# A change to a kernel

A Trainium2 kernel in raw Bass. Each change is traced through the code before it is run; then its result is given, and at the end why.

## The inputs

From the reference program:

~~~python
kernel_name = 'mk_xattn_ffn_d2_seqx_r8_f35d84'
~~~

The reference program's inputs, by name, type and shape:

~~~text
x: float32 [32, 128, 128]
ctx_1024: float32 [32, 77, 128]
L0_xattn_Wq: float32 [128, 128]
L0_xattn_bq: float32 [128]
L0_xattn_Wk: float32 [128, 128]
L0_xattn_bk: float32 [128]
L0_xattn_Wv: float32 [128, 128]
L0_xattn_bv: float32 [128]
L0_xattn_Wo: float32 [128, 128]
L0_xattn_bo: float32 [128]
L0_ffn_Wg: float32 [128, 16]
L0_ffn_w1: float32 [16, 128, 512]
L0_ffn_w2: float32 [16, 512, 128]
L1_ffn_W_up: float32 [512, 128]
L1_ffn_W_down: float32 [128, 512]
L1_ffn_W_q: float32 [512, 128]
L1_ffn_keys: float32 [4, 64, 2, 64]
L1_ffn_down_embed: float32 [512, 128]
L1_ffn_up_embed: float32 [512, 128]
~~~

## The kernel

This version passes the check below. Parts that the changes do not touch are left out, as marked.

~~~python
from contextlib import ExitStack
import numpy as np
import concourse.bass as bass
from concourse import mybir
F32 = mybir.dt.float32
BF16 = mybir.dt.bfloat16
U32 = mybir.dt.uint32
ALU = mybir.AluOpType
ACT = mybir.ActivationFunctionType
AXX = mybir.AxisListType.X
P = 128
D = 128
NT = 32
BT = 4
TT = 2 * BT
NB = NT // BT
NI = NB // 2
TK = 77
HEADS_A = 16
DH = D // HEADS_A
KJ = TK // HEADS_A
KA = KJ * HEADS_A
NE = 16
CAP = NT * P // NE
# ... lines 25 to 27 left out
HP = 4
NK = 64
# ... lines 30 to 37 left out
EPS = 1e-5
MASKED = -1e30
DUMP = NT * P
class Steps:
    def __init__(self, eng, sem):
        self.eng, self.sem, self.n = eng, sem, 0
    def turn(self):
        self.eng.sem_clear(self.sem)
        self.n = 0
    def mark(self, ins):
        ins.then_inc(self.sem, 1)
        self.n += 1
        return self.n
    def need(self, n):
        self.eng.wait_ge(self.sem, n)
    def __call__(self, ins):
        self.need(self.mark(ins))
def program(nc, a):
    with ExitStack() as ctx:
        def sb(name, shape, dt=F32):
            return ctx.enter_context(nc.sbuf_tensor(f"{name}_sb", shape, dt))
        def sem(name):
            return ctx.enter_context(nc.semaphore(name))
        bank = [ctx.enter_context(nc.psum_tensor(f"bank{n}", [P, 512], F32)) for n in range(8)]
        two = range(2)
        x_all = sb("x_all", [P, NT, D])
        ctx_nat = sb("ctx_nat", [TK, NT, D])
        ctx_t = sb("ctx_t", [P, NT, TK])
        ident = sb("ident", [P, P])
        head_mask = sb("head_mask", [P, KA])
        before = sb("before", [P, P], BF16)
        ones_bf = sb("ones_bf", [P, P], BF16)
        causal = sb("causal", [P, TK])
# ... lines 71 to 77 stand in the diff
        vv = [arena[:, p, :].rearrange("p (h w) -> p h w", h=HP) for p in two]
        pp = [arena[:, 2 + p, :].rearrange("p (h w) -> p h w", h=HP) for p in two]
        zeros = arena[:, 2, 0:1024]
        he = [arena[:, 0, p * FC * CAP:(p + 1) * FC * CAP].rearrange("p (c s) -> p c s", c=FC) for p in two]
        xe = [arena[:, 1, b * CAP:(b + 1) * CAP].rearrange("p (s d) -> p s d", s=2) for b in range(NBUF)]
        xe_t = [arena[:, 1, (NBUF + p) * CAP:(NBUF + p + 1) * CAP] for p in two]
        ye = [arena[:, 1, (NBUF + 2 + p) * CAP:(NBUF + 3 + p) * CAP].rearrange("p (s d) -> p s d", s=2) for p in two]
        xh_t = [arena[:, 3, p * BT * P:(p + 1) * BT * P].rearrange("p (b t) -> p b t", b=BT) for p in two]
        wq = sb("wq", [P, D])
        wk_t = sb("wk_t", [P, D])
        wv_t = sb("wv_t", [P, D])
        wo_t = sb("wo_t", [P, D])
# ... lines 90 to 99 stand in the diff
        up_e = sb("up_e", [P, FC, D])
        wq1 = sb("wq1", [P, HP, D])
        keys1 = sb("keys1", [P, HP, NK])
# ... lines 103 to 107 left out
        mv, mv2 = sb("mv", [P, TT, 2]), sb("mv2", [P, TT, 2])
        ve, rstd, nb, ve2, rstd2, nb2 = (sb(n, [P, TT]) for n in "ve rstd nb ve2 rstd2 nb2".split())
        xn = [sb(f"xn{p}", [P, BT, D]) for p in two]
        xn_t = [sb(f"xn_t{p}", [P, BT, P]) for p in two]
# ... lines 112 to 122 stand in the diff
        lexp = sb("lexp", [P, TT, NE])
        lsum = sb("lsum", [P, TT])
        e_less = sb("e_less", [P, TT])
        onehot = sb("onehot", [P, TT, NE], BF16)
        oh_sums = sb("oh_sums", [P, BT, NE], BF16)
        carry = sb("carry", [P, NE], BF16)
        place = sb("place", [P, TT, NE])
        loc = sb("loc", [P, TT])
        valid = sb("valid", [P, TT])
        row_f = sb("row_f", [P, TT])
        scatter_row = [sb(f"scatter_row{n}", [P, TT], U32) for n in two]
        w1 = [sb(f"w1_{b}", [P, F]) for b in range(NBUF)]
        w2 = [sb(f"w2_{b}", [P, FC, D]) for b in range(NBUF)]
        made_row = sb("made_row", [P, NT], U32)
        yg = [sb(f"yg{p}", [P, BT, D]) for p in two]
# ... lines 138 to 141 left out
        cbias, cscale, cve2, cve3, crstd, cnb = ([sb(f"{n}{p}", [P, BT]) for p in two] for n in "cbias cscale cve2 cve3 crstd cnb".split())
        cbn2, cbn3 = ([sb(f"{n}{p}", [P, BT, 6]) for p in two] for n in "cbn2 cbn3".split())
        cmv2, cmv3 = ([sb(f"{n}{p}", [P, BT, 2]) for p in two] for n in "cmv2 cmv3".split())
# ... lines 145 to 150 left out
        made_x = picked_all[:, :, :].rearrange("p o w -> p (o w)")[:, 0:NT * D].rearrange("p (n d) -> p n d", n=NT)
# ... lines 152 to 159 left out
        wts_kv, wts_a, wts_d, wts_z, ctx_in = map(sem, "wts_kv wts_a wts_d wts_z ctx_in".split())
        held = sem("held")
        consts, pool_steps, dve_steps, act_steps = sem("consts"), sem("pool_steps"), sem("dve_steps"), sem("act_steps")
        x_in = [sem(f"x_in{p}") for p in two]
        zeroed = sem("zeroed")
# ... lines 165 to 174 stand in the diff
        xet_mm, xet_ready, h_mm, h_lo, h_hi, y_mm, y_ready = map(sem, "xet_mm xet_ready h_mm h_lo h_hi y_mm y_ready".split())
        y_out = [sem(f"y_out{p}") for p in two]
        made_row_ready = sem("made_row_ready")
        gathered = [sem(f"gathered{n}") for n in range(NB)]
        cc_mm, cc_ready = sem("cc_mm"), sem("cc_ready")
        (x2_ready, cstat2_ready, crstd2_ready, cstat3_ready, crstd3_ready, cxnt_mm, cxnt_ready, csc_mm, cmax_ready, cbias_ready, cexp_ready, cpt_mm,
         cpt_ready, co_mm, x3_ready, croot3_ready) = map(sem, (
            "x2_ready cstat2_ready crstd2_ready cstat3_ready crstd3_ready cxnt_mm cxnt_ready csc_mm cmax_ready cbias_ready cexp_ready cpt_mm "
            "cpt_ready co_mm x3_ready croot3_ready").split())
        (down_mm, xt3_mm, xt3_ready, cxh_ready, sim_mm, sim_ready, score_mm, up_mm, h1_ready, near_ready, vv_ready,
         best_ready, own_ready, bexp_ready, norm_ready, pp_ready, picked_ready, weighed, silu_ready, tail_ready, wt_mm,
         out_mm, x4_ready) = map(sem, (
            "down_mm xt3_mm xt3_ready cxh_ready sim_mm sim_ready score_mm up_mm h1_ready near_ready vv_ready "
            "best_ready own_ready bexp_ready norm_ready pp_ready picked_ready weighed silu_ready tail_ready wt_mm "
            "out_mm x4_ready").split())
        xt_in = [sem(f"xt_in{p}") for p in two]
        wt_ready = [sem(f"wt_ready{p}") for p in two]
# ... lines 192 to 197 left out
        stored = [sem(f"stored{p}") for p in two]
# ... lines 199 to 215 left out
        def _(sp):
# ... lines 217 to 227 left out
            sp.dma_start(keys1[:, :, :], a["keys"]).then_inc(wts_z, 16)
# ... lines 229 to 236 left out
            for n in two:
                for p in two:
                    sp.wait_ge(scattered[n][p], 16 * BT * (NI // 2))
# ... lines 240 to 244 left out
            def experts(i, more):
                for b in range(NBUF):
# ... lines 247 to 252 left out
                    if more:
# ... lines 254 to 256 left out
            with sp.Fori(0, NE // NBUF - 1) as i:
                experts(i, True)
            experts(NE // NBUF - 1, False)
# ... lines 260 to 282 left out
        def _(pool):
            step = Steps(pool, pool_steps)
            step(pool.memset(ident[:, :], 0.0))
            step(pool.affine_select(out=ident[:, :], in_=ident[:, :], compare_op=ALU.not_equal, fill=1.0, base=0,
                                    pattern=[[-1, P]], channel_multiplier=1))
            hm = head_mask[:, :].rearrange("p (j h) -> p j h", j=KJ)
            step(pool.memset(head_mask[:, :], 1.0))
            step(pool.affine_select(out=hm, in_=hm, compare_op=ALU.is_ge, fill=0.0, base=0,
# ... lines 291 to 297 stand in the diff
            pool.nop().then_inc(consts, 1)
            step(pool.memset(before[:, :], 1.0))
            step(pool.affine_select(out=before[:, :], in_=before[:, :], compare_op=ALU.is_ge, fill=0.0, base=-1,
# ... lines 301 to 303 left out
            step(pool.affine_select(out=causal[:, :], in_=causal[:, :], compare_op=ALU.is_ge, fill=MASKED, base=0,
                                    pattern=[[-1, TK]], channel_multiplier=1))
            step(pool.iota(expert_less[:, :], [[1, NE]], -NE, 0, True))
# ... lines 307 to 326 stand in the diff
                pool.wait_ge(oh_ready, i + 1)
                step(pool.tensor_tensor(oh_sums[:, :, :], onehot[:, 0:BT, :], onehot[:, BT:TT, :], ALU.add))
                step(pool.tensor_tensor(oh_sums[:, 0:2, :], oh_sums[:, 0:2, :], oh_sums[:, 2:4, :], ALU.add))
                step(pool.tensor_tensor(oh_sums[:, 0, :], oh_sums[:, 0, :], oh_sums[:, 1, :], ALU.add))
                pool.wait_ge(loc_mm, i + 1)
# ... lines 332 to 341 stand in the diff
                step(pool.tensor_tensor(row_f[:, :], row_f[:, :], dump_row[:, tiles], ALU.add))
                if i >= 2:
                    for p in two:
                        pool.wait_ge(scattered[i % 2][p], 16 * BT * (i // 2))
                pool.tensor_copy(scatter_row[i % 2][:, :], row_f[:, :]).then_inc(rows_ready, 1)
            def scatters(i, p):
                pool.wait_ge(xh_ready, 2 * i + p + 1)
                hold(pool, rows_ready, i + 1)
                for t in range(BT):
# ... lines 351 to 371 stand in the diff
                for n in range(g * BT, g * BT + BT):
                    pool.indirect_dma_start(out=made_x[:, n, :], out_offset=None, in_=a["made"],
                                            in_offset=bass.IndirectOffsetOnAxis(ap=made_row[:, n:n + 1], axis=0)
                                            ).then_inc(gathered[g], 16)
            def biases3(g):
# ... lines 377 to 380 left out
                step(pool.tensor_tensor(cnb[p][:, :], cmv3[p][:, :, 0], crstd[p][:, :], ALU.mult))
                pool.tensor_scalar(cnb[p][:, :], cnb[p][:, :], -1.0, None, ALU.mult).then_inc(crstd3_ready, 1)
            for p in two:
                pool.wait_ge(y_out[p], 16 + 16 * (NE // 2))
# ... lines 385 to 393 left out
            def sums(i, p):
                pool.wait_ge(near_ready, 2 * i + p + 1)
                pool.tensor_tensor(vv[p][:, 0:HP - 1, 0:DENSE].rearrange("p h (i j) -> p h i j", i=XI),
                                   near[p][:, 0:HP - 1, 2 * TOP:3 * TOP].unsqueeze(3).broadcast_to([P, HP - 1, XI, NK]),
                                   sim_y[p][:, :, :].unsqueeze(2).broadcast_to([P, HP - 1, XI, NK]),
                                   ALU.add).then_inc(vv_ready, 1)
            def weigh(i, p):
                pool.wait_ge(pp_ready, 2 * i + p + 1)
                pool.wait_ge(picked_ready, 1 + 2 * i + p + 1)
                pool.tensor_tensor(pp[p][:, :, :], pp[p][:, :, :], picked[p][:, :, :], ALU.mult).then_inc(weighed, 1)
# ... lines 404 to 409 left out
        def _(act):
            begin(act, (*wt_ready, xet_ready, h1_ready))
            for t, name in ((wk_t, "wk_t"), (wv_t, "wv_t")):
                act.dma_start(t[:, :], a[name]).then_inc(wts_kv, 16)
            for t, src in ((bk[:, :], a["bk"].rearrange("(e o) -> e o", o=1)), (bv[:, :], a["bv"].rearrange("(e o) -> e o", o=1))):
# ... lines 415 to 421 stand in the diff
            def normalise(first, dst, scale, bias, done):
                for t in range(BT):
# ... lines 424 to 431 stand in the diff
            def tokens_out(i, p):
                act.wait_ge(xnt_mm, 2 * i + p + 1)
                if i:
                    act.wait_ge(sc_mm, 2 * (i - 1) + p + 1)
                copy(xnt_ready, xn_t[p][:, :, :], bank[2 + p][:, :].rearrange("p (b t) -> p b t", b=BT))
            def keys_out(i, p):
# ... lines 438 to 440 left out
                copy(g_ready, gk[p][:, :, :], bank[p][:, 0:BT * KA].rearrange("p (b k) -> p b k", b=BT))
            def exps(i, p):
                act.wait_ge(shift_ready, 2 * i + p + 1)
                act.activation(attn[p][:, :, :], attn[p][:, :, :], ACT.Exp, scale=DH ** -0.5).then_inc(exp_ready, 1)
            def probabilities_out(i, p):
# ... lines 446 to 452 stand in the diff
                    act.wait_ge(lg_mm, 2 * (i - 1) + p + 1)
                copy(xht_ready, xh_t[p], bank[6][:, :].rearrange("p (b t) -> p b t", b=BT))
            def slot_rows(i, p):
                act.wait_ge(rstd2_ready, i + 1)
                if i >= 2:
                    act.wait_ge(scattered[i % 2][p], 16 * BT * (i // 2))
                normalise(i * TT + p * BT, rows_of[i % 2][p], rstd2[:, p * BT:p * BT + BT], nb2[:, p * BT:p * BT + BT], xh_ready)
            def choice_exps(i):
                act.wait_ge(lshift_ready, i + 1)
                act.activation(lexp[:, :, :], lexp[:, :, :], ACT.Exp).then_inc(lexp_ready, 1)
            def turn(i, j, more):
                exps(i, 0)
                if j is not None:
# ... lines 466 to 471 stand in the diff
                    normalised(i + 1, 0)
                    normalised(i + 1, 1)
                attended_out(i, 1)
                if j is not None:
                    choice_exps(j)
# ... lines 477 to 490 stand in the diff
                turn(i, i - 1 if i else None, i + 1 < NI)
            slot_rows(NI - 1, 1)
            choice_exps(NI - 1)
            for n, (lo, hi) in enumerate(pieces):
                act.wait_ge(cc_mm, n + 1)
                copy(cc_ready, ctx_row[:, lo:hi], bank[(0, 2, 3, 4, 6)[n]][:, 0:hi - lo])
            with act.Fori(0, NE // NBUF) as i:
                def slots_out(b):
                    act.wait_ge(h_mm, 1 + NBUF * i + max(b - 1, 0))
                    act.wait_ge(xet_mm, 1 + NBUF * i + b + 1)
                    copy(xet_ready, xe_t[b % 2][:, :], bank[b % 2][:, 0:CAP])
# ... lines 502 to 511 left out
                        slots_out(b + 2)
            def tokens_out(g):
                act.wait_ge(cxnt_mm, g + 1)
# ... lines 515 to 521 stand in the diff
                step(act.activation(cve2[p][:, :], cmv2[p][:, :, 1], ACT.Ln, bias=eps_d[:, 0:1], scale=float(D)))
                if g >= 2:
                    act.wait_ge(cbias_ready, g - 1)
                act.activation(cscale[p][:, :], cve2[p][:, :], ACT.Exp, scale=-0.5).then_inc(crstd2_ready, 1)
            def roots3(g):
                p = g % 2
                act.wait_ge(cstat3_ready, g + 1)
                step(act.activation(cve3[p][:, :], cmv3[p][:, :, 1], ACT.Ln, bias=eps1[:, 0:1]))
                if g >= 2:
                    act.wait_ge(crstd3_ready, g - 1)
                act.activation(crstd[p][:, :], cve3[p][:, :], ACT.Exp, scale=-0.5).then_inc(croot3_ready, 1)
            def exps(g):
# ... lines 534 to 538 left out
                for t in range(BT):
                    ins = act.activation(sc[p][:, t, :], sc[p][:, t, :], ACT.Exp, bias=cbias[p][:, t:t + 1],
                                         scale=cscale[p][:, t:t + 1], accum_out=csum[p][:, t:t + 1])
                ins.then_inc(cexp_ready, 1)
            def probabilities_out(g):
# ... lines 544 to 546 left out
                copy(cpt_ready, p_t[g % 2][:, :, :], bank[4 * (g % 2) + 2][0:TK, :].rearrange("p (b t) -> p b t", b=BT))
# ... lines 548 to 552 left out
            def last_tokens_out(g):
                act.wait_ge(xt3_mm, g + 1)
                copy(xt3_ready, x3_t[:, g * BT:g * BT + BT, :],
                     bank[4 * (g % 2) + 3][:, :].rearrange("p (b t) -> p b t", b=BT))
            act.preload_act_table_set("natural_log_exp_and_others")
            tokens_out(0)
            roots2(0)
# ... lines 560 to 588 left out
            def best_exps(i):
                for p in two:
                    act.wait_ge(best_ready, 1 + 2 * i + p + 1)
                    act.activation(bexp[p][:, :, :], best[p][:, :, :], ACT.Exp).then_inc(bexp_ready, 1)
            def exps(i, p):
# ... lines 594 to 598 left out
                act.activation(pp[p][:, :, :], vv[p][:, :, :], ACT.Exp).then_inc(pp_ready, 1)
# ... lines 600 to 608 left out
            def turn(i, j, more):
# ... lines 610 to 616 left out
                if more:
# ... lines 618 to 621 left out
                if more:
# ... lines 623 to 639 left out
        def _(pe):
            begin(pe, (xet_mm, h_mm, y_mm, up_mm))
            pe.wait_ge(consts, 1)
            def tile(i, p, t):
                return x_all[:, i * TT + p * BT + t, :]
            def keys_values(i, p):
                blk = slice(i * TT + p * BT, i * TT + p * BT + BT)
# ... lines 647 to 649 left out
                kv = bank[p][:, :].rearrange("p (v b k) -> p v b k", v=2, b=BT)
                pe.matmul(kv[:, 0], wk_t[:, :], ctx_t[:, blk, 0:KA], start=True, stop=True)
                pe.matmul(kv[:, 1], wv_t[:, :], ctx_t[:, blk, 0:KA], start=True, stop=True).then_inc(kv_mm, 1)
# ... lines 653 to 664 stand in the diff
                if i:
                    pe.wait_ge(shift_ready, 2 * (i - 1) + p + 1)
                for t in range(BT):
                    ins = pe.transpose(bank[2 + p][:, t * P:(t + 1) * P], xn[p][:, t, :], ident[:, :])
                ins.then_inc(xnt_mm, 1)
# ... lines 670 to 695 stand in the diff
                    pe.wait_ge(xht_ready, 2 * i + p)
                for t in range(BT):
                    ins = pe.transpose(bank[6][:, t * P:(t + 1) * P], tile(i, p, t), ident[:, :])
# ... lines 699 to 705 stand in the diff
                    ins = pe.matmul(bank[7][:, (p * BT + t) * NE:(p * BT + t + 1) * NE], xh_t[p][:, t, :], wg_c[:, :],
                                    start=True, stop=True)
                ins.then_inc(lg_mm, 1)
            def places(i):
                o = bank[7][:, 256:256 + TT * NE]
                pe.wait_ge(oh_ready, i + 1)
                pe.matmul(o, before[:, :], onehot[:, :, :], start=True, stop=False)
                for t in range(TT - 1):
                    left = TT - 1 - t
                    pe.matmul(o[:, (t + 1) * NE:].rearrange("p (b e) -> p b e", b=left), ones_bf[:, :],
                              onehot[:, t:t + 1, :].broadcast_to([P, left, NE]), start=False, stop=False)
                if i:
                    pe.wait_ge(carry_ready, i)
                pe.matmul(o.rearrange("p (b e) -> p b e", b=TT), ones_bf[:, :],
                          carry[:, :].unsqueeze(1).broadcast_to([P, TT, NE]), start=False, stop=True).then_inc(loc_mm, 1)
# ... lines 721 to 723 left out
            pe.wait_ge(consts, 2)
            pe.wait_ge(wts_a, 16 * 5)
            pe.matmul(bank[7][:, 0:NE], centre[:, :], wg[:, :], start=True, stop=True).then_inc(wg_mm, 1)
# ... lines 727 to 730 left out
            def turn(i, j, more):
# ... lines 732 to 739 left out
                if more:
# ... lines 741 to 773 left out
            pe.wait_ge(loc_read, NI)
# ... lines 775 to 807 left out
            pe.wait_ge(y_ready, 1 + NE)
# ... lines 809 to 868 left out
            def keys(i):
# ... lines 870 to 902 left out
            def turn(i, j, more):
# ... lines 904 to 906 left out
                if more:
                    keys(i + 1)
# ... lines 909 to 911 left out
                for p in two:
                    down(i, p)
                    if more:
# ... lines 915 to 917 left out
            keys(FIRST)
# ... lines 919 to 928 left out
            for p in two:
                back(NT // 2 - 1, p, more=False)
# ... lines 931 to 933 left out
        def _(dve):
            begin(dve, (y_ready, x4_ready, best_ready, picked_ready))
            step = Steps(dve, dve_steps)
            def own_tile(i, p, t):
                return x_all[:, i * TT + p * BT + t, :]
            def own_statistics(i, p, bn, mv, done):
# ... lines 940 to 942 left out
                for t in range(BT):
                    ins = dve.bn_aggr(mv[:, p * BT + t, :], bn[:, p * BT + t, :])
# ... lines 945 to 951 stand in the diff
                dve.wait_ge(kv_mm, 2 * i + p + 1)
                if i:
# ... lines 954 to 956 left out
                for v, (dst, bias, done) in enumerate(((km, bk, km_ready), (vm, bv, vm_ready))):
                    dve.scalar_tensor_tensor(out=dst[p][:, :, :], in0=kv[:, v], scalar=bias[:, 0:1],
                                             in1=head_mask[:, :].unsqueeze(1).broadcast_to([P, BT, KA]),
                                             op0=ALU.add, op1=ALU.mult).then_inc(done, 1)
            def values(i, p):
# ... lines 962 to 970 stand in the diff
                if i:
                    dve.wait_ge(at_mm, 2 * (i - 1) + p + 1)
                s = bank[2 + p][:, 0:BT * KA].rearrange("p (b j h) -> p b j h", b=BT, j=KJ)
                m = smax[p][:, :].rearrange("p (b h) -> p b h", b=BT)
                step(dve.tensor_reduce(m, s.rearrange("p b j h -> p b h j"), AXX, ALU.max))
                dve.tensor_tensor(attn[p][:, :, :].rearrange("p b (j h) -> p b j h", j=KJ), s,
                                  m.unsqueeze(2).broadcast_to([P, BT, KJ, HEADS_A]), ALU.subtract).then_inc(shift_ready, 1)
            def divide(i, p):
                dve.wait_ge(exp_ready, 2 * i + p + 1)
                s = attn[p][:, :, :].rearrange("p b (j h) -> p b j h", j=KJ)
                m = ssum[p][:, :].rearrange("p (b h) -> p b h", b=BT)
                step(dve.tensor_reduce(m, s.rearrange("p b j h -> p b h j"), AXX, ALU.add))
                step(dve.reciprocal(ssum[p][:, :], ssum[p][:, :]))
                dve.tensor_tensor(s, s, m.unsqueeze(2).broadcast_to([P, BT, KJ, HEADS_A]), ALU.mult).then_inc(attn_ready, 1)
            def add_attention(i, p):
                blk = x_all[:, i * TT + p * BT:i * TT + p * BT + BT, :]
                dve.wait_ge(o_mm, 2 * i + p + 1)
                dve.tensor_tensor(blk, blk, bank[4 + p][:, :].rearrange("p (b d) -> p b d", b=BT), ALU.add).then_inc(x1_ready, 1)
            def statistics2(i, p):
                if i:
                    dve.wait_ge(rstd2_ready, i)
                hold(dve, x1_ready, 2 * i + p + 1)
                own_statistics(i, p, bn2, mv2, stat2_ready)
            def choices(i):
                lg = bank[7][:, 0:TT * NE].rearrange("p (b e) -> p b e", b=TT)
                numbers = expert_less[:, :].unsqueeze(1).broadcast_to([P, TT, NE])
                dve.wait_ge(lg_mm, 2 * i + 2)
                if i:
                    dve.wait_ge(carry_ready, i)
                    dve.wait_ge(rows_ready, i)
                step(dve.tensor_reduce(lmax[:, :], lg, AXX, ALU.max))
                step(dve.tensor_tensor(logit[:, :, :], lg, lmax[:, :].unsqueeze(2).broadcast_to([P, TT, NE]), ALU.subtract))
                step(dve.scalar_tensor_tensor(out=place[:, :, :], in0=logit[:, :, :], scalar=0.0, in1=numbers,
                                              op0=ALU.is_ge, op1=ALU.mult))
                step(dve.tensor_reduce(e_less[:, :], place[:, :, :], AXX, ALU.min))
# ... lines 1006 to 1012 stand in the diff
                                  ALU.mult).then_inc(lshift_ready, 1)
            def locations(i):
                dve.wait_ge(loc_mm, i + 1)
                dve.wait_ge(oh_ready, i + 1)
                if i:
                    dve.wait_ge(rows_ready, i)
                dve.tensor_tensor(place[:, :, :], onehot[:, :, :],
                                  bank[7][:, 256:256 + TT * NE].rearrange("p (b e) -> p b e", b=TT),
                                  ALU.mult).then_inc(loc_read, 1)
                dve.wait_ge(loc_read, i + 1)
                dve.tensor_reduce(loc[:, :], place[:, :, :], AXX, ALU.add).then_inc(loc_ready, 1)
            def gates(i):
                dve.wait_ge(lexp_ready, i + 1)
                step(dve.tensor_reduce(lsum[:, :], lexp[:, :, :], AXX, ALU.add))
                step(dve.reciprocal(lsum[:, :], lsum[:, :]))
                dve.wait_ge(rows_ready, i + 1)
                step(dve.tensor_tensor(gate[:, i * TT:i * TT + TT], lsum[:, :], valid[:, :], ALU.mult))
            def turn(i, j, more):
# ... lines 1031 to 1036 left out
                if more:
                    statistics1(i + 1, 0)
# ... lines 1039 to 1042 left out
                if more:
                    keys_values(i + 1, 0)
                add_attention(i, 1)
                if more:
                    keys_values(i + 1, 1)
                statistics2(i, 1)
                if i + 2 < NI:
                    statistics1(i + 2, 1)
# ... lines 1051 to 1065 stand in the diff
            statistics1(1, 1)
# ... lines 1067 to 1072 stand in the diff
                made = bank[1 + 4 * r][:, 0:HP * NK].rearrange("p (c k) -> p c k", c=HP)
                dve.tensor_copy(put[:, 0:2, 0:NK - XI], made[:, 0:2, XI:NK])
                dve.tensor_copy(put[:, 0:2, NK - XI:NK], made[:, 0:2, 0:XI])
                dve.tensor_copy(put[:, 2:4], made[:, 2:4]).then_inc(z_ready, 1)
            gates(NI - 1)
            with dve.Fori(0, NE // NBUF) as i:
# ... lines 1079 to 1083 left out
                def rows_out(b):
                    dve.wait_ge(y_mm, 1 + NBUF * i + b + 1)
                    dve.wait_ge(y_out[b % 2], 16 + 32 * i + 16 * (b // 2))
                    dve.tensor_copy(ye[b % 2][:, :, :], bank[6 + b % 2][:, 0:CAP].rearrange("p (s d) -> p s d", s=2)
# ... lines 1088 to 1097 left out
            def combine(g):
                dve.wait_ge(gathered[g], 16 * BT)
                for n in range(g * BT, g * BT + BT):
                    ins = dve.scalar_tensor_tensor(out=tile(n), in0=made_x[:, n, :], scalar=gate[:, n:n + 1],
                                                   in1=tile(n), op0=ALU.mult, op1=ALU.add)
                ins.then_inc(x2_ready, 1)
            def statistics(g, bn, mv, done):
# ... lines 1105 to 1108 left out
                for t in range(BT):
                    ins = dve.bn_aggr(mv[p][:, t, :], bn[p][:, t, :])
                ins.then_inc(done, 1)
# ... lines 1112 to 1121 left out
            def maximum(g):
# ... lines 1123 to 1128 left out
                dve.tensor_reduce(cmax[p][:, :], sc[p][:, :, :], AXX, ALU.max, negate=True).then_inc(cmax_ready, 1)
            def biases(g):
# ... lines 1131 to 1133 left out
                dve.tensor_tensor(cbias[p][:, :], cmax[p][:, :], cscale[p][:, :], ALU.mult).then_inc(cbias_ready, 1)
# ... lines 1135 to 1182 left out
            def own_sums(i, p):
                dve.wait_ge(near_ready, 2 * i + p + 1)
                dve.tensor_tensor(vv[p][:, HP - 1, 0:DENSE].rearrange("p (i j) -> p i j", i=XI),
                                  near[p][:, HP - 1, 2 * TOP:3 * TOP].unsqueeze(2).broadcast_to([P, XI, NK]),
                                  sims(p)[:, 1, HP - 1, :].unsqueeze(1).broadcast_to([P, XI, NK]),
                                  ALU.add).then_inc(own_ready, 1)
# ... lines 1189 to 1220 left out
            def result(j, p):
                dve.wait_ge(out_mm, 2 * j + p + 1)
                xs = x_all[:, bass.ds(2 * j + p, 1), :].rearrange("p o d -> p (o d)")
                dve.tensor_tensor(xs, xs, bank[4 * p + 3][:, 0:D], ALU.add).then_inc(x4_ready, 1)
# ... lines 1225 to 1258 left out
def kernel(**inputs):
# ... lines 1260 to 1262 left out
    keys = i["L1_ffn_keys"].transpose(2, 0, 3, 1)
    keys = keys.reshape(2, HP // 2, 2 * NK, NK).reshape(HP, P, NK).transpose(1, 0, 2)
# ... lines 1265 to 1280 left out
~~~

## The check

Each version is built for the chip and then run in the instruction-level simulator with its race detector on. The run must end, and the outputs must be finite and agree with the reference within bounds. A version can fail by a data race, a semaphore race, a deadlock, NaN or inf, wrong values, a read of memory that it has not written, or a refusal by the build. The simulator fills memory that was never written with NaN and refuses most reads of bytes that still belong to an earlier tile.

## Change 1, to the kernel above

~~~diff
--- before.py
+++ after.py
@@ -71,7 +71,6 @@
         expert_less = sb("expert_less", [P, NE])
         centre = sb("centre", [P, P])
         dump_row = sb("dump_row", [P, NT])
-        minus_half = sb("minus_half", [P, TT])
         eps1 = sb("eps1", [P, 1])
         eps_d = sb("eps_d", [P, 1])
         arena = sb("arena", [P, 4, HP * WIDE])
@@ -90,10 +89,11 @@
         bq = sb("bq", [P, 1])
         bk = sb("bk", [P, 1])
         bv = sb("bv", [P, 1])
-        bo_rows = sb("bo_rows", [KA, D])
+        bo_rows = sb("bo_rows", [P, D])
         wg = sb("wg", [P, NE])
         wg_c = sb("wg_c", [P, NE])
-        bq_rows = sb("bq_rows", [P, P])
+        wq_c = sb("wq_c", [P, D])
+        wq_sum = sb("wq_sum", [P, 1])
         w_up_t = sb("w_up_t", [P, F])
         w_down_t = sb("w_down_t", [P, FC, D])
         down_t = sb("down_t", [P, PE_N])
@@ -112,11 +112,11 @@
         km = [sb(f"km{p}", [P, BT, KA]) for p in two]
         vm = [sb(f"vm{p}", [P, BT, KA]) for p in two]
         gk = [sb(f"gk{p}", [P, BT, KA]) for p in two]
-        uv = [sb(f"uv{p}", [KA, BT, D]) for p in two]
+        uv = [sb(f"uv{p}", [P, BT // 2, D]) for p in two]
         smax = [sb(f"smax{p}", [P, BT * HEADS_A]) for p in two]
         ssum = [sb(f"ssum{p}", [P, BT * HEADS_A]) for p in two]
         attn = [sb(f"attn{p}", [P, BT, KA]) for p in two]
-        attn_t = [sb(f"attn_t{p}", [KA, BT, P]) for p in two]
+        attn_t = [sb(f"attn_t{p}", [P, BT // 2, P]) for p in two]
         xh = [sb(f"xh{p}", [P, BT, D]) for p in two]
         logit = sb("logit", [P, TT, NE])
         lmax = sb("lmax", [P, TT])
@@ -165,10 +165,10 @@
         z_mm, z_ready = sem("z_mm"), sem("z_ready")
         (stat1_ready, rstd1_ready, stat2_ready, rstd2_ready, xn_ready, xnt_mm, xnt_ready, kv_mm, km_ready, vm_ready, g_mm, g_ready, u_mm, u_ready,
          sc_mm, shift_ready, exp_ready, attn_ready, at_mm, at_ready, o_mm, x1_ready, xh_ready, xht_mm, xht_ready,
-         lg_mm, lshift_ready, lexp_ready, oh_ready, carry_ready, loc_mm, loc_read, loc_ready, rows_ready, wg_mm, wg_ready) = map(sem, (
+         lg_mm, lshift_ready, lexp_ready, oh_ready, carry_ready, loc_mm, loc_read, loc_ready, rows_ready, wg_mm, wg_ready, wq_ready, root1_ready, root2_ready, o_even) = map(sem, (
             "stat1_ready rstd1_ready stat2_ready rstd2_ready xn_ready xnt_mm xnt_ready kv_mm km_ready vm_ready g_mm g_ready u_mm u_ready "
             "sc_mm shift_ready exp_ready attn_ready at_mm at_ready o_mm x1_ready xh_ready xht_mm xht_ready "
-            "lg_mm lshift_ready lexp_ready oh_ready carry_ready loc_mm loc_read loc_ready rows_ready wg_mm wg_ready").split())
+            "lg_mm lshift_ready lexp_ready oh_ready carry_ready loc_mm loc_read loc_ready rows_ready wg_mm wg_ready wq_ready root1_ready root2_ready o_even").split())
         scattered = [[sem(f"scattered{n}{p}") for p in two] for n in two]
         w_in = [sem(f"w_in{b}") for b in range(NBUF)]
         xe_in = [sem(f"xe_in{b}") for b in range(NBUF)]
@@ -291,7 +291,6 @@
                                     pattern=[[0, KJ], [-DH, HEADS_A]], channel_multiplier=1))
             step(pool.affine_select(out=hm, in_=hm, compare_op=ALU.is_ge, fill=0.0, base=DH - 1,
                                     pattern=[[0, KJ], [DH, HEADS_A]], channel_multiplier=-1))
-            step(pool.memset(minus_half[:, :], -0.5))
             step(pool.memset(eps1[:, :], EPS))
             step(pool.memset(eps_d[:, :], EPS * D))
             step(pool.tensor_scalar(centre[:, :], ident[:, :], -1.0 / D, None, ALU.add))
@@ -307,20 +306,21 @@
             step(pool.iota(dump_row[:, :], [[P, NT]], DUMP, 1, True))
             step(pool.memset(carry[:, :], 0.0))
             pool.nop().then_inc(consts, 1)
-            def roots1(i):
-                pool.wait_ge(stat1_ready, 2 * i + 2)
+            def biases1(i):
+                pool.wait_ge(root1_ready, i + 2)
                 if i:
                     pool.wait_ge(xn_ready, 2 * i)
-                step(pool.tensor_scalar(ve[:, :], mv[:, :, 1], EPS, None, ALU.add))
-                step(pool.tensor_tensor(rstd[:, :], ve[:, :], minus_half[:, :], ALU.pow))
                 step(pool.tensor_tensor(nb[:, :], mv[:, :, 0], rstd[:, :], ALU.mult))
-                pool.tensor_scalar(nb[:, :], nb[:, :], -1.0, None, ALU.mult).then_inc(rstd1_ready, 1)
-            def roots2(i):
-                pool.wait_ge(stat2_ready, 2 * i + 2)
+                pool.tensor_scalar(nb[:, :], nb[:, :], -1.0, 1.0, ALU.mult, ALU.add).then_inc(rstd1_ready, 1)
+            def first_biases1(p):
+                tiles = slice(p * BT, p * BT + BT)
+                pool.wait_ge(root1_ready, p + 1)
+                step(pool.tensor_tensor(nb[:, tiles], mv[:, tiles, 0], rstd[:, tiles], ALU.mult))
+                pool.tensor_scalar(nb[:, tiles], nb[:, tiles], -1.0, 1.0, ALU.mult, ALU.add).then_inc(rstd1_ready, 1)
+            def biases2(i):
+                pool.wait_ge(root2_ready, i + 1)
                 if i:
                     pool.wait_ge(xh_ready, 2 * i)
-                step(pool.tensor_scalar(ve2[:, :], mv2[:, :, 1], EPS, None, ALU.add))
-                step(pool.tensor_tensor(rstd2[:, :], ve2[:, :], minus_half[:, :], ALU.pow))
                 step(pool.tensor_tensor(nb2[:, :], mv2[:, :, 0], rstd2[:, :], ALU.mult))
                 pool.tensor_scalar(nb2[:, :], nb2[:, :], -1.0, None, ALU.mult).then_inc(rstd2_ready, 1)
             def counts(i):
@@ -332,10 +332,11 @@
                 pool.tensor_tensor(carry[:, :], carry[:, :], oh_sums[:, 0, :], ALU.add).then_inc(carry_ready, 1)
             def rows(i):
                 tiles = slice(i * TT, i * TT + TT)
+                pool.wait_ge(oh_ready, i + 1)
+                step(pool.tensor_scalar(row_f[:, :], e_less[:, :], float(CAP), float(NE * CAP), ALU.mult, ALU.add))
                 pool.wait_ge(loc_ready, i + 1)
                 pool.tensor_scalar(valid[:, :], loc[:, :], float(CAP), None, ALU.is_lt)
                 step(pool.tensor_scalar(loc[:, :], loc[:, :], float(CAP - 1), None, ALU.min))
-                step(pool.tensor_scalar(row_f[:, :], e_less[:, :], float(CAP), float(NE * CAP), ALU.mult, ALU.add))
                 step(pool.tensor_tensor(gather_row[:, tiles], row_f[:, :], loc[:, :], ALU.add))
                 step(pool.tensor_tensor(row_f[:, :], gather_row[:, tiles], dump_row[:, tiles], ALU.subtract))
                 step(pool.tensor_tensor(row_f[:, :], row_f[:, :], valid[:, :], ALU.mult))
@@ -351,21 +352,23 @@
                     pool.indirect_dma_start(out=a["slots"], out_offset=bass.IndirectOffsetOnAxis(
                         ap=scatter_row[i % 2][:, p * BT + t:p * BT + t + 1], axis=0), in_=rows_of[i % 2][p][:, t, :], in_offset=None
                     ).then_inc(scattered[i % 2][p], 16)
-            roots1(0)
+            first_biases1(0)
             step(pool.memset(zeros, 0.0))
+            first_biases1(1)
             for n in range(4):
                 pool.dma_start(a["slots"][n * 1024:(n + 1) * 1024, :].rearrange("(p r) d -> p (r d)", p=P),
                                zeros).then_inc(zeroed, 16)
-            roots1(1)
+            biases1(1)
             for i in range(NI):
-                roots2(i)
-                counts(i)
+                biases2(i)
+                if i + 1 < NI:
+                    counts(i)
                 rows(i)
                 if i == 0:
                     pool.wait_ge(zeroed, 64)
                 scatters(i, 0)
                 if i + 2 < NI:
-                    roots1(i + 2)
+                    biases1(i + 2)
                 scatters(i, 1)
             pool.tensor_copy(made_row[:, :], gather_row[:, :]).then_inc(made_row_ready, 1)
             def gathers(g):
@@ -415,7 +418,7 @@
                 act.dma_start(t, src).then_inc(wts_kv, 16)
             for t, src in ((wq[:, :], a["wq"]), (wo_t[:, :], a["wo_t"]), (bq[:, :], a["bq"].rearrange("(e o) -> e o", o=1)),
                            (wg[:, :], a["wg"]),
-                           (bo_rows[:, :], a["bo"].rearrange("(o e) -> o e", o=1).broadcast_to([KA, D]))):
+                           (bo_rows[:, :], a["bo"].rearrange("(o e) -> o e", o=1).broadcast_to([P, D]))):
                 act.dma_start(t, src).then_inc(wts_a, 16)
             def copy(done, dst, src):
                 act.activation(dst, src, ACT.Copy).then_inc(done, 1)
@@ -424,8 +427,27 @@
                     ins = act.activation(dst[:, t, :], x_all[:, first + t, :], ACT.Identity,
                                          bias=bias[:, t:t + 1], scale=scale[:, t:t + 1])
                 ins.then_inc(done, 1)
+            step = Steps(act, act_steps)
+            def root(dst, var, bias):
+                step(act.activation(dst, var, ACT.Ln, bias=bias[:, 0:1]))
+                return act.activation(dst, dst, ACT.Exp, scale=-0.5)
+            def roots1(i):
+                act.wait_ge(stat1_ready, 2 * i + 2)
+                if i > 1:
+                    act.wait_ge(rstd1_ready, i + 1)
+                root(rstd[:, :], mv[:, :, 1], eps1).then_inc(root1_ready, 1)
+            def first_roots1(p):
+                act.wait_ge(stat1_ready, p + 1)
+                tiles = slice(p * BT, p * BT + BT)
+                root(rstd[:, tiles], mv[:, tiles, 1], eps1).then_inc(root1_ready, 1)
+            def roots2(i):
+                act.wait_ge(stat2_ready, 2 * i + 2)
+                if i:
+                    act.wait_ge(rstd2_ready, i)
+                    act.wait_ge(lshift_ready, i)
+                root(rstd2[:, :], mv2[:, :, 1], eps1).then_inc(root2_ready, 1)
             def normalised(i, p):
-                act.wait_ge(rstd1_ready, i + 1)
+                act.wait_ge(rstd1_ready, i + 2 if i else p + 1)
                 if i:
                     act.wait_ge(xnt_mm, 2 * (i - 1) + p + 1)
                 normalise(i * TT + p * BT, xn[p], rstd[:, p * BT:p * BT + BT], nb[:, p * BT:p * BT + BT], xn_ready)
@@ -446,7 +468,7 @@
                 act.wait_ge(at_mm, 2 * i + p + 1)
                 if i:
                     act.wait_ge(o_mm, 2 * (i - 1) + p + 1)
-                copy(at_ready, attn_t[p][:, :, :], bank[4 + p][0:KA, :].rearrange("p (b t) -> p b t", b=BT))
+                copy(at_ready, attn_t[p][:, :, :], bank[4 + p][:, 0:BT // 2 * P].rearrange("p (b t) -> p b t", b=BT // 2))
             def attended_out(i, p):
                 act.wait_ge(xht_mm, 2 * i + p + 1)
                 if i:
@@ -466,6 +488,8 @@
                     slot_rows(j, 1)
                 probabilities_out(i, 0)
                 exps(i, 1)
+                if more:
+                    roots1(i + 1)
                 probabilities_out(i, 1)
                 attended_out(i, 0)
                 if more:
@@ -477,14 +501,20 @@
                 if more:
                     keys_out(i + 1, 0)
                     tokens_out(i + 1, 0)
+                roots2(i)
+                if more:
                     keys_out(i + 1, 1)
                 slot_rows(i, 0)
                 if more:
                     tokens_out(i + 1, 1)
+            act.preload_act_table_set("natural_log_exp_and_others")
+            act.wait_ge(consts, 1)
+            first_roots1(0)
             normalised(0, 0)
-            normalised(0, 1)
+            first_roots1(1)
             keys_out(0, 0)
             tokens_out(0, 0)
+            normalised(0, 1)
             keys_out(0, 1)
             tokens_out(0, 1)
             for i in range(NI):
@@ -515,7 +545,6 @@
                 if g >= 2:
                     act.wait_ge(csc_mm, g - 1)
                 copy(cxnt_ready, xn_t[g % 2][:, :, :], bank[4 * (g % 2)][:, :].rearrange("p (b t) -> p b t", b=BT))
-            step = Steps(act, act_steps)
             def roots2(g):
                 p = g % 2
                 act.wait_ge(cstat2_ready, g + 1)
@@ -653,12 +682,14 @@
             def projected_keys(i, p):
                 pe.wait_ge(km_ready, 2 * i + p + 1)
                 pe.wait_ge(vm_ready, 2 * i + p + 1)
-                pe.matmul(bank[p][:, 0:BT * KA], wq[:, :], km[p][:, :, :].rearrange("p b k -> p (b k)"),
+                pe.wait_ge(wq_ready, 1)
+                pe.matmul(bank[p][:, 0:BT * KA], wq_c[:, :], km[p][:, :, :].rearrange("p b k -> p (b k)"),
                           start=True, stop=True).then_inc(g_mm, 1)
             def values(i, p):
                 pe.wait_ge(g_ready, 2 * i + p + 1)
-                for t in range(BT):
-                    ins = pe.matmul(bank[p][0:KA, t * D:(t + 1) * D], vm[p][:, t, :], wo_t[:, :], start=True, stop=True)
+                for u in range(BT // 2):
+                    ins = pe.matmul(bank[p][:, u * D:(u + 1) * D], vm[p][:, 2 * u:2 * u + 2, :].rearrange("p b k -> p (b k)"),
+                                    wo_t[:, :], start=True, stop=True)
                 ins.then_inc(u_mm, 1)
             def tokens_t(i, p):
                 pe.wait_ge(xn_ready, 2 * i + p + 1)
@@ -670,26 +701,30 @@
             def scores(i, p):
                 pe.wait_ge(xnt_ready, 2 * i + p + 1)
                 pe.wait_ge(g_ready, 2 * i + p + 1)
-                pe.wait_ge(wg_ready, 1)
-                pe.matmul(bank[2 + p][:, 0:BT * KA], bq_rows[:, :], km[p][:, :, :].rearrange("p b k -> p (b k)"),
-                          start=True, stop=False)
                 for t in range(BT):
                     ins = pe.matmul(bank[2 + p][:, t * KA:(t + 1) * KA], xn_t[p][:, t, :], gk[p][:, t, :],
-                                    start=False, stop=t == BT - 1)
+                                    start=True, stop=True)
                 ins.then_inc(sc_mm, 1)
             def probabilities_t(i, p):
                 pe.wait_ge(attn_ready, 2 * i + p + 1)
                 if i:
                     pe.wait_ge(x1_ready, 2 * (i - 1) + p + 1)
-                for t in range(BT):
-                    ins = pe.transpose(bank[4 + p][0:KA, t * P:(t + 1) * P], attn[p][:, t, :], ident[:, :])
+                for u in range(BT // 2):
+                    ins = pe.transpose(bank[4 + p][:, u * P:(u + 1) * P],
+                                       attn[p][:, 2 * u:2 * u + 2, :].rearrange("p b k -> p (b k)"), ident[:, :])
                 ins.then_inc(at_mm, 1)
             def attention(i, p):
                 pe.wait_ge(at_ready, 2 * i + p + 1)
                 pe.wait_ge(u_ready, 2 * i + p + 1)
-                for t in range(BT):
-                    ins = pe.matmul(bank[4 + p][:, t * D:(t + 1) * D], attn_t[p][:, t, :], uv[p][:, t, :], start=True, stop=True)
-                ins.then_inc(o_mm, 1)
+                for odd, done in ((0, o_even), (1, o_mm)):
+                    if odd:
+                        pe.wait_ge(o_even, 2 * i + p + 1)
+                    keys = slice(odd * KA, odd * KA + KA)
+                    for u in range(BT // 2):
+                        t = 2 * u + odd
+                        ins = pe.matmul(bank[4 + p][:, t * D:(t + 1) * D], attn_t[p][keys, u, :], uv[p][keys, u, :],
+                                        start=True, stop=True)
+                    ins.then_inc(done, 1)
             def attended_t(i, p):
                 pe.wait_ge(x1_ready, 2 * i + p + 1)
                 if 2 * i + p:
@@ -699,7 +734,7 @@
                 ins.then_inc(xht_mm, 1)
             def logits(i, p):
                 pe.wait_ge(xht_ready, 2 * i + p + 1)
-                pe.wait_ge(wg_ready, 2)
+                pe.wait_ge(wg_ready, 1)
                 if i:
                     pe.wait_ge(loc_read, i)
                 for t in range(BT):
@@ -945,7 +980,7 @@
                 ins.then_inc(done, 1)
             def statistics1(i, p):
                 if i:
-                    dve.wait_ge(rstd1_ready, i)
+                    dve.wait_ge(rstd1_ready, i + 1)
                 hold(dve, x_in[p], 16 + 32 * i + 32)
                 own_statistics(i, p, bn, mv, stat1_ready)
             def keys_values(i, p):
@@ -962,9 +997,9 @@
                 dve.wait_ge(u_mm, 2 * i + p + 1)
                 if i:
                     dve.wait_ge(o_mm, 2 * (i - 1) + p + 1)
-                dve.scalar_tensor_tensor(out=uv[p][:, :, :], in0=bo_rows[:, :].unsqueeze(1).broadcast_to([KA, BT, D]),
+                dve.scalar_tensor_tensor(out=uv[p][:, :, :], in0=bo_rows[:, :].unsqueeze(1).broadcast_to([P, BT // 2, D]),
                                          scalar=1.0 / HEADS_A,
-                                         in1=bank[p][0:KA, :].rearrange("p (b d) -> p b d", b=BT),
+                                         in1=bank[p][:, 0:BT // 2 * D].rearrange("p (b d) -> p b d", b=BT // 2),
                                          op0=ALU.mult, op1=ALU.add).then_inc(u_ready, 1)
             def shift(i, p):
                 dve.wait_ge(sc_mm, 2 * i + p + 1)
@@ -1006,7 +1041,7 @@
                 dve.tensor_tensor(onehot[:, :, :], numbers, e_less[:, :].unsqueeze(2).broadcast_to([P, TT, NE]),
                                   ALU.is_equal).then_inc(oh_ready, 1)
             def choice_shift(i):
-                dve.wait_ge(rstd2_ready, i + 1)
+                dve.wait_ge(root2_ready, i + 1)
                 if i:
                     dve.wait_ge(lexp_ready, i)
                 dve.tensor_tensor(lexp[:, :, :], logit[:, :, :], rstd2[:, :].unsqueeze(2).broadcast_to([P, TT, NE]),
@@ -1051,15 +1086,20 @@
                 if j is not None:
                     gates(j)
                 choices(i)
-                choice_shift(i)
+                if more:
+                    choice_shift(i)
             step.turn()
             statistics1(0, 0)
-            statistics1(0, 1)
             dve.wait_ge(consts, 2)
             dve.wait_ge(wts_kv, 64)
             dve.wait_ge(wts_a, 16 * 5)
-            dve.tensor_copy(bq_rows[:, :], bq[:, :].broadcast_to([P, P])).then_inc(wg_ready, 1)
+            step(dve.tensor_reduce(wq_sum[:, :], wq[:, :], AXX, ALU.add))
+            step(dve.scalar_tensor_tensor(out=wq_sum[:, :], in0=wq_sum[:, :], scalar=-1.0, in1=bq[:, :],
+                                          op0=ALU.mult, op1=ALU.add))
+            step(dve.tensor_scalar(wq_sum[:, :], wq_sum[:, :], 1.0 / D, None, ALU.mult))
+            dve.tensor_scalar(wq_c[:, :], wq[:, :], wq_sum[:, 0:1], None, ALU.add).then_inc(wq_ready, 1)
             keys_values(0, 0)
+            statistics1(0, 1)
             keys_values(0, 1)
             dve.wait_ge(wg_mm, 1)
             dve.tensor_copy(wg_c[:, :], bank[7][:, 0:NE]).then_inc(wg_ready, 1)
@@ -1067,6 +1107,7 @@
             for i in range(NI):
                 turn(i, i - 1 if i else None, i + 1 < NI)
             locations(NI - 1)
+            choice_shift(NI - 1)
             dve.wait_ge(z_mm, 2 * HP)
             for r in two:
                 put = z1[:, :].rearrange("p (c r k) -> p c r k", c=HP, r=2)[:, :, r]
~~~

### Trace

1. Hunks in order.
- `minus_half` is dropped. `bo_rows` goes from KA to 128 partitions. `bq_rows` gives way to `wq_c` [P,D] and `wq_sum` [P,1].
- `uv` and `attn_t` become [P, BT//2, 128].
- Four semaphores are new: `wq_ready`, `root1_ready`, `root2_ready`, `o_even`.
- Pool: `roots1/roots2` become `biases1`, `first_biases1`, `biases2`. `rows` computes `row_f` earlier, and the last `counts` is skipped.
- Act: new `roots1`, `first_roots1`, `roots2`. `step` is created earlier, a table preload is added, and the start is reordered.
- PE: paired `values`, paired `probabilities_t`, `attention` in even and odd halves, `scores` without a bias matmul, and `wg_ready` 1 in `logits`.
- DVE: wait values, `values` shapes, `choice_shift`, and the start reordered.

2. Space and shapes. KJ = 77//16 = 4 and KA = 64, so two blocks make 128. NB = 8 and NI = 4. Per partition, `uv` and `attn_t` shrink by 1024 bytes a buffer, and `wq_c` replaces a `bq_rows` of the same size. SBUF use falls.

3. Algebra of the query bias. Pool forms `nb = -mean*rstd + 1`, so `xn` is n+1, n being the normalised row. `wq_sum` becomes (bq − Σwq)/D, and `wq_c = wq + wq_sum` per partition e. The score weight is then Σ(n+1)(wq+s) = n·wq + s·Σn + Σwq + D·s. Since Σn = 0, this is n·wq + bq, which matches the deleted `bq_rows` matmul. The three DVE reductions are each a `step`, and `wq` and `bq` are covered by `wts_a, 16 * 5`. PE reads `wq_c` behind `wq_ready`, 1.

4. Scores without the accumulating first matmul. Are the written bits at risk? Each t writes 64 separate columns of bank 2+p with `start=True, stop=True`. The Trainium skill's PSUM page says first_mm clears bits of the bank, not data; nothing accumulates here, so all four blocks survive.

5. Paired values and transposes. For u=0, `vm[:, 0:2]` is a [128,128] stationary operand: output rows 0–63 belong to t=0, rows 64–127 to t=1. The transpose of `attn[:, 0:2]` gives the same row split. DVE and Act copy columns 0:256, all of them written. `bo_rows` now holds 128 rows by DMA. bo/16, weighted by 16 heads each summing to 1, gives bo.

6. Attention halves: can two row tiles meet in one bank? Even matmuls use rows 0–63 (t=0,2) and odd ones rows 64–127 (t=1,3), all into bank 4+p. The PSUM page says that different row tiles may not write one bank at once. `pe.wait_ge(o_even, 2 * i + p + 1)` stands between them; its values are 1, 2, …, 8, one increment per call on the last even matmul. Matmuls complete in program order, so both evens are done. The next bank writer, `probabilities_t`, waits on `x1_ready`, which follows `o_mm`. Both operands start at partition 0 or at 64, legal row positions. The question closes.

7. First-tile counters. `first_roots1(0)` waits `stat1_ready` 1 and makes `root1_ready` 1; Pool makes `rstd1_ready` 1; `normalised(0,0)` waits p+1 = 1. For p=1 each is 2. `biases1(1)` waits `root1_ready` 3 and `xn_ready` 2, then gives `rstd1_ready` 3, and `normalised(1,·)` waits 3. At i=3, `biases1(3)` waits 5 and gives 5. `statistics1(i)` waits i+1: 2 for i=1 (both first halves read), 4 for i=3, which is `biases1(2)`. `mv` cannot be overwritten early.

8. `rstd` overwrite in `roots1(1)` has no `rstd1_ready` wait. Could Pool still be reading? Act ran `normalised(0,1)` earlier, which waited for `rstd1_ready` 2, so Pool's reads are complete. Act's own earlier reads are complete too: `exps(0,1)`, before `roots1(1)` on Act, came through the chain from `xn_ready`. The in-place Ln then Exp has the `step` wait between.

9. `rstd2` and `mv2`. `roots2(i)` waits `rstd2_ready` i (Pool's last read) and `lshift_ready` i (DVE's `choice_shift(i-1)`). `slot_rows(i-1,1)` is earlier on Act than `probabilities_out(i,1)`, and the wait on `stat2_ready` in `roots2(i)` follows that copy through `at_ready` and `o_mm`. `choice_shift(i)` now needs only `root2_ready`, which is what it reads. `statistics2(i)` waits `rstd2_ready` i, which follows both readers of `mv2`.

10. Bias tiles and tables. `eps1` is memset before the first `consts` increment, and Act waits `consts` 1 before `first_roots1(0)`. The skill's ScalarE page gives one set with exp and ln, with copies as filler, and that set is preloaded.

11. Starting deadlock? DVE now runs `keys_values(0,0)` before `statistics1(0,1)`; Act needs `stat1_ready` 2 before `keys_out(0,0)`. PE can only withhold `kv_mm` 1 by waiting for `xn` of half 1; lines 727–730 are left out, so PE's exact order is unseen. Act's `keys_out`, `tokens_out`, `normalised(0,1)` sequence suits PE working half by half. No printed wait makes a cycle.

12. Steady-state deadlock? In turn i, Act's `roots1(i+1)` waits for `statistics1(i+1,0)`. DVE issues that before `add_attention(i,1)`, and it needs `rstd1_ready` i+2, given by Pool's `biases1(i)` earlier. Pool's `biases1(i+2)` sits between `scatters(i,0)` and `scatters(i,1)`, and needs Act's turn i+1. There `slot_rows(i,1)` and `exps` precede `roots1(i+2)` and do not need `scatters(i,1)`. `roots2(i)` waits for `statistics2(i,1)`, behind DVE's `keys_values(i+1,1)`, which needs PE's kv and not `keys_out(i+1,1)`. No cycle appears in the printed lines.

13. Last `counts` skipped. `carry_ready` ends at 3; `places(3)` and `choices(3)` wait 3. `rows` gained its own `oh_ready` wait, so `e_less` is safe, and `row_f`'s previous reader is covered by the `rows_ready` hold. `choice_shift(3)` after `locations(3)` reads unchanged `logit` and feeds `choice_exps(3)`; `gates(3)` still follows it.

14. `wg_ready` now has one increment, from `wg_c`, and `logits` waits 1. `minus_half` has no remaining printed user. The act `step` counter simply continues from its earlier total.

15. Forecast. The riskiest new access is the odd row-tile matmul into the bank of the even one, closed by the `o_even` wait. The remaining doubt is PE's unseen order at the start. No fault was found, so the version is expected to pass.

Verdict before the run: it passes the check (chance of passing: 83 in 100).

### Result

The version passed the check. It also gave the right result on a Trainium2 chip.

## Why change 1 passed

A near version failed with a data race:

~~~text
PsumBankConflict: PSUM bank conflict (core 0): PE WRITE(bank4) and the earlier PE WRITE(bank4) both use PSUM bank 4, partitions 0-31, and nothing orders them: the earlier instruction is PE instruction #30 and engine PE is only synchronized with PE instructions through #27. PSUM collision: two Tensor Engine matmuls from different row tiles (stationary operands at SBUF partitions 0 and 64, tiling mode 64x128) write the same PSUM bank quadrant (partitions 0-127 and 0-127) without ordering. The PE array runs different row tiles of one tiling mode concurrently; on trn2 this is NRT error 1004 (PSUM_COLLISION) at 4 or more fp32 columns per matmul and silently wrong sums at 1-2 columns.
[cut]
~~~

From that version to this one:

~~~diff
--- before.py
+++ after.py
@@ -166,8 +166,8 @@
         (stat1_ready, rstd1_ready, stat2_ready, rstd2_ready, xn_ready, xnt_mm, xnt_ready, kv_mm, km_ready, vm_ready, g_mm, g_ready, u_mm, u_ready,
          sc_mm, shift_ready, exp_ready, attn_ready, at_mm, at_ready, o_mm, x1_ready, xh_ready, xht_mm, xht_ready,
-         lg_mm, lshift_ready, lexp_ready, oh_ready, carry_ready, loc_mm, loc_read, loc_ready, rows_ready, wg_mm, wg_ready, wq_ready, root1_ready, root2_ready) = map(sem, (
+         lg_mm, lshift_ready, lexp_ready, oh_ready, carry_ready, loc_mm, loc_read, loc_ready, rows_ready, wg_mm, wg_ready, wq_ready, root1_ready, root2_ready, o_even) = map(sem, (
             "stat1_ready rstd1_ready stat2_ready rstd2_ready xn_ready xnt_mm xnt_ready kv_mm km_ready vm_ready g_mm g_ready u_mm u_ready "
             "sc_mm shift_ready exp_ready attn_ready at_mm at_ready o_mm x1_ready xh_ready xht_mm xht_ready "
-            "lg_mm lshift_ready lexp_ready oh_ready carry_ready loc_mm loc_read loc_ready rows_ready wg_mm wg_ready wq_ready root1_ready root2_ready").split())
+            "lg_mm lshift_ready lexp_ready oh_ready carry_ready loc_mm loc_read loc_ready rows_ready wg_mm wg_ready wq_ready root1_ready root2_ready o_even").split())
         scattered = [[sem(f"scattered{n}{p}") for p in two] for n in two]
         w_in = [sem(f"w_in{b}") for b in range(NBUF)]
@@ -717,9 +717,13 @@
                 pe.wait_ge(at_ready, 2 * i + p + 1)
                 pe.wait_ge(u_ready, 2 * i + p + 1)
-                for t in range(BT):
-                    keys = slice(t % 2 * KA, t % 2 * KA + KA)
-                    ins = pe.matmul(bank[4 + p][:, t * D:(t + 1) * D], attn_t[p][keys, t // 2, :], uv[p][keys, t // 2, :],
-                                    start=True, stop=True)
-                ins.then_inc(o_mm, 1)
+                for odd, done in ((0, o_even), (1, o_mm)):
+                    if odd:
+                        pe.wait_ge(o_even, 2 * i + p + 1)
+                    keys = slice(odd * KA, odd * KA + KA)
+                    for u in range(BT // 2):
+                        t = 2 * u + odd
+                        ins = pe.matmul(bank[4 + p][:, t * D:(t + 1) * D], attn_t[p][keys, u, :], uv[p][keys, u, :],
+                                        start=True, stop=True)
+                    ins.then_inc(done, 1)
             def attended_t(i, p):
                 pe.wait_ge(x1_ready, 2 * i + p + 1)
~~~

The riskiest place is `attention`. The original kernel kept every block's keys on partitions 0 to 63. Packing two blocks puts even blocks on partitions 0 to 63 and odd blocks on 64 to 127, while all four products go into `bank[4 + p]`. These are two row tiles writing one bank.

The rule stands in the message and in the Trainium skill's PSUM page: different row tiles of one tiling mode may not write the same PSUM bank quadrant at the same time, and software must order them.

The near version looped `for t in range(BT)` with `t % 2 * KA`, alternating rows 0 and 64 with no wait. Its message names PE writes to bank4, stationary operands at partitions 0 and 64, and PE synchronised only through #27 when #30 had to be ordered. The passing version issues both even blocks first, increments `o_even` on the last one, and runs `pe.wait_ge(o_even, 2 * i + p + 1)` before the odd pair. The count goes 1 to 8, one increment per call. The next writer of the bank, `probabilities_t`, waits on `x1_ready`, which follows `o_mm`.

The query bias also survives. With `xn` equal to n + 1 and `wq_c` equal to wq + (bq − Σwq)/D, and Σn = 0, the product is n·wq + bq.

The trace in hindsight. The forecast was right, and step 6 decided it: it raised the two row tiles and closed them with `o_even`.

Step 3 says "the three DVE reductions": one is a `tensor_reduce`, the other two steps are a `scalar_tensor_tensor` and a `tensor_scalar`. Step 9 says `choice_shift(i)` "now needs only `root2_ready`": for i above 0 it also waits on `lexp_ready, i`. Step 12 gives `rstd1_ready` i+2 to "Pool's `biases1(i)`": for i = 0 that value, 2, comes from `first_biases1(1)`.

Step 11 rested on PE's left-out order, and its "can only withhold" was a guess, as lines of PE's `keys_values` are also left out. The pass settles that doubt about a starting deadlock.

To carry over. When a change packs two blocks' contractions onto partitions 0 to 63 and 64 to 127, check whether matmuls from the two row tiles in one tiling mode write the same PSUM bank quadrant, and if so that a completion wait or an explicit drain orders one tile's writes before the other's.
